# A change to a kernel

A Trainium2 kernel in raw Bass. Each change is traced through the code before it is run; then its result is given, and at the end why.

## The inputs

From the reference program:

~~~python
kernel_name = 'mk_macaron_d1_jaxref_r8_9af496'
~~~

The reference program's inputs, by name, type and shape:

~~~text
L0_attn_x: float32 [16, 256, 128]
L0_attn_W_in: float32 [256, 128]
L0_attn_conv_w: float32 [128, 1, 5]
L0_attn_conv_b: float32 [128]
L0_attn_a_param: float32 [128]
L0_attn_W_out: float32 [128, 128]
L0_attn_ln_w: float32 [128]
L0_attn_ln_b: float32 [128]
L0_ffn_router_weight: float32 [32, 128]
L0_ffn_router_bias: float32 [32]
L0_ffn_gate_w: float32 [32, 64, 128]
L0_ffn_up_w: float32 [32, 64, 128]
L0_ffn_down_w: float32 [32, 128, 64]
L0_ffn_shared_gate_w: float32 [128, 128]
L0_ffn_shared_up_w: float32 [128, 128]
L0_ffn_shared_down_w: float32 [128, 128]
~~~

## The kernel

This version passes the check below. Parts that the changes do not touch are left out, as marked.

~~~python
from contextlib import ExitStack
import concourse.bass as bass
from concourse import mybir
F32 = mybir.dt.float32
F32R = mybir.dt.float32r
ALU = mybir.AluOpType
ACT = mybir.ActivationFunctionType
AX = mybir.AxisListType
P = 128
SEQS, SEQ = 16, 256
BLK = 512
NBLK = SEQS * SEQ // BLK
TT = BLK // P
SB = BLK // SEQ
E, I = 32, 64
NPAIR = E * I // P
NT = NPAIR + 1
NG, PG = 4, E // 4
GTOP, TOP = 2, 4
SCALE = 2.5
K = 5
PADK = K // 2
EPS = 1e-5
FAR, GONE = -2.0e38, -3.0e38
# ... lines 25 to 33 left out
WIN_G, WIN_V, WOUT, WROUTER = 0, 1, 2, 3
class Steps:
    def __init__(self, engine, sem, base):
        self.engine, self.sem, self.base, self.n = engine, sem, base, 0
    def done(self, instruction):
        instruction.then_inc(self.sem, 1)
        self.n += 1
    def wait(self):
        self.engine.wait_ge(self.sem, self.base + self.n)
def macaron_kernel(nc, x, W_in, conv_w, conv_b, a_param, W_out, ln_w, ln_b, router_w, router_b,
# ... lines 44 to 46 left out
    with ExitStack() as ctx:
# ... lines 48 to 58 left out
        side_td = side[:, :].rearrange("p (t d) -> p t d", t=TT)
# ... lines 60 to 69 left out
        hold = sb("hold", [P, 1])
        beat_at = sb("beat_at", [P, NG, NG])
        bias_b = sb("bias_b", [P, E])
        lnw_b = sb("lnw_b", [P, P])
# ... lines 74 to 87 left out
        LN = (1, 2, 3, 4)
        stats = {k: sb(f"stats{k}", [P, TT, 6]) for k in LN}
# ... lines 90 to 94 left out
        normed = {k: sb(f"normed{k}", [P, TT, P]) for k in LN}
        xT_hi = {k: sb(f"xT_hi{k}", [P, BLK], F32R) for k in (1, 2, 4)}
        xT_lo = {k: sb(f"xT_lo{k}", [P, BLK], F32R) for k in (1, 2, 4)}
        x_ln = sb("x_ln", [P, TT, P])
        x_res = sb("x_res", [P, TT, P])
        x1 = sb("x1", [P, TT, P])
        x1_b = sb("x1_b", [P, TT, P])
        x2 = sb("x2", [P, TT, P])
        x2_kept = sb("x2_kept", [P, TT, P])
        x3 = sb("x3", [P, TT, P])
# ... lines 105 to 107 left out
        conv = [sb("conv0", [P, SB, SEQ]), sb("conv1", [P, SB, SEQ])]
# ... lines 109 to 112 left out
        res = sb("res", [P, TT, P])
        scaled = sb("scaled", [P, TT, P])
# ... lines 115 to 117 left out
        logit_silu = sb("logit_silu", [P, TT, E])
        logit_inv = sb("logit_inv", [P, TT, E])
        score = sb("score", [P, TT, E])
        biased = sb("biased", [P, TT, E])
        hi4 = sb("hi4", [P, TT * NG, 4])
        lo4 = sb("lo4", [P, TT * NG, 4])
        hi2 = sb("hi2", [P, TT * NG, 2])
        lo2a = sb("lo2a", [P, TT * NG, 2])
        lo2b = sb("lo2b", [P, TT * NG, 2])
        lo2 = sb("lo2", [P, TT * NG, 2])
        hi1 = sb("hi1", [P, TT * NG, 1])
        lo1a = sb("lo1a", [P, TT * NG, 1])
        lo1b = sb("lo1b", [P, TT * NG, 1])
        lo1 = sb("lo1", [P, TT * NG, 1])
        gsum = sb("gsum", [P, TT, NG])
        gdiff = sb("gdiff", [P, TT, NG * NG])
        beats = sb("beats", [P, TT * NG, NG])
        grank = sb("grank", [P, TT * NG])
        gmask = sb("gmask", [P, TT * NG])
        masked0 = sb("masked0", [P, TT, E])
        masked = sb("masked", [P, TT, E + TOP])
        top8 = sb("top8", [P, TT, 8])
        replaced = sb("replaced", [P, TT, E + TOP])
        chosen = sb("chosen", [P, TT, E])
        wsum = sb("wsum", [P, TT])
        wsum_e = sb("wsum_e", [P, TT])
        winv = sb("winv", [P, TT])
        weight = sb("weight", [P, TT, E])
        w_tok = sb("w_tok", [P, TT, P], F32R)
# ... lines 147 to 166 left out
        ffn_added = {k: sem(f"ffn_added{k}") for k in (1, 4)}
        ln_stats = {k: sem(f"ln_stats{k}") for k in LN}
        ln_scale = {k: sem(f"ln_scale{k}") for k in LN}
        ln_normed = {k: sem(f"ln_normed{k}") for k in LN}
# ... lines 171 to 176 left out
        logit_silu_done = {k: sem(f"logit_silu_done{k}") for k in (1, 4)}
        route = {k: sem(f"route{k}") for k in (1, 4)}
        route_transposed = {k: sem(f"route_transposed{k}") for k in (1, 4)}
        wT_done = {k: sem(f"wT_done{k}") for k in (1, 4)}
        x_ln_loaded = sem("x_ln_loaded")
        x_res_loaded = sem("x_res_loaded")
# ... lines 183 to 186 left out
        mix = sem("mix")
        y_hi_done = sem("y_hi_done")
        y_lo_done = sem("y_lo_done")
        mix_out_ready = sem("mix_out_ready")
        res_done = sem("res_done")
        x1_b_done = sem("x1_b_done")
        scaled_done = sem("scaled_done")
# ... lines 194 to 210 stand in the diff
        block = ctx.enter_context(nc.Block())
        setup_banks = [gate_ps[0], gate_ps[1], up_ps[0], up_ps[1]]
        def setup_bank(n):
            return setup_banks[n % len(setup_banks)][:, :]
        def is_block(b, n):
            return isinstance(b, int) and b == n
        def ffns_before(k, b):
            if k == 1:
                return 0 if is_block(b, 0) else b * 2 - 1
            return b * 2 + (1 if is_block(b, NBLK - 1) else 2)
        def first_tile(k, b):
            return ffns_before(k, b) * NT
        def first_pair(k, b):
            return ffns_before(k, b) * NPAIR
        def start_parity(k, b):
            if k == 1:
                return 0 if is_block(b, 0) else NT % 2
            return NT % 2 if is_block(b, NBLK - 1) else 0
# ... lines 229 to 231 left out
        def _(sp):
            def load_x_ln(b):
                if not is_block(b, 0):
                    sp.wait_ge(ln_normed[1], b)
                sp.dma_start(x_ln[:, :, :], x_blk[b]).then_inc(x_ln_loaded, 16)
            def load_x_res(b):
                if not is_block(b, 0):
                    sp.wait_ge(ffn_added[1], b)
                sp.dma_start(x_res[:, :, :], x_blk[b]).then_inc(x_res_loaded, 16)
            def store(b):
                sp.wait_ge(ffn_added[4], b + 1)
                sp.dma_start(out_blk[b], x3[:, :, :]).then_inc(stored, 16)
# ... lines 244 to 248 left out
            sp.dma_start(raw[0:E, WROUTER, :], router_w).then_inc(raw_loaded[0], 16)
# ... lines 250 to 274 left out
            sp.wait_ge(stored, 16 * NBLK)
        @block.gpsimd
        def _(pool):
            pool.dma_start(bias_b[:, :], router_b.partition_broadcast(P)).then_inc(vec_loaded, 16)
            pool.dma_start(lnw_b[:, :], ln_w.partition_broadcast(P)).then_inc(vec_loaded, 16)
            pool.dma_start(lnb_b[:, :], ln_b.partition_broadcast(P)).then_inc(vec_loaded, 16)
            pool.dma_start(taps[:, :], conv_w.rearrange("d o k -> d (o k)")).then_inc(vec_loaded, 16)
            pool.dma_start(cbias[:, :], conv_b.unsqueeze(1)).then_inc(vec_loaded, 16)
            pool.dma_start(a_raw[:, :], a_param.unsqueeze(1)).then_inc(vec_loaded, 16)
# ... lines 284 to 287 left out
            const.wait()
# ... lines 289 to 291 left out
            const.done(nc.gpsimd.affine_select(
                out=beat_at[:, :, :], in_=zeros[:, 0:NG * NG].rearrange("p (g h) -> p g h", g=NG),
                fill=1e-37, compare_op=ALU.is_gt, base=0, pattern=[[1, NG], [-1, NG]], channel_multiplier=0))
            spread = [[-2, NPAIR], [-1, 2], [0, I]]
            as_rows = lambda t: t[:, :, :].rearrange("p n (e i) -> p n e i", e=2)
            const.done(nc.gpsimd.affine_select(out=as_rows(pick_half), in_=zeros[:, :].rearrange("p (e i) -> p e i", e=2).unsqueeze(1)
                                               .broadcast_to([P, NPAIR, 2, I]), fill=1.0,
                                               compare_op=ALU.not_equal, base=0,
                                               pattern=spread, channel_multiplier=1))
            const.wait()
            const.done(nc.gpsimd.affine_select(out=as_rows(pick), in_=as_rows(pick_half), fill=1.0,
                                               compare_op=ALU.not_equal, base=-E,
                                               pattern=spread, channel_multiplier=1))
            assert const.n == 7
            def hidden_low(k, b, j):
# ... lines 307 to 309 left out
                nc.gpsimd.tensor_tensor(hid_lo[s][:, :], hid[s][:, :], hid_hi[s][:, :].bitcast(F32),
                                        ALU.subtract).then_inc(hid_lo_done, 1)
            def norm_scale(k, b):
                st = Steps(pool, ln_scale[k], b * 4)
                pool.wait_ge(ln_stats[k], b * 2 + 2)
                st.done(nc.gpsimd.tensor_tensor(neg_mean[k][:, :], zeros[:, 0:TT], meanvar[k][:, :, 0],
                                                ALU.subtract))
                st.done(nc.gpsimd.tensor_tensor(var_eps[k][:, :], meanvar[k][:, :, 1], eps[:, :], ALU.add))
                st.wait()
                st.done(nc.gpsimd.tensor_tensor(rstd[k][:, :], var_eps[k][:, :], neg_half[:, :], ALU.pow))
                st.wait()
                st.done(nc.gpsimd.tensor_tensor(shift[k][:, :], neg_mean[k][:, :], rstd[k][:, :], ALU.mult))
            def ffn1_unit(i, main=True, tail=True):
# ... lines 323 to 333 stand in the diff
                        hidden_low(1, i, j)
            def ffn2_unit(i, main=True, chain=True, prepare=True):
                for j in range(NT):
                    if chain and j == AT2["norm 2"]:
                        norm_scale(2, i)
                    if chain and j == AT2["add ln_b"]:
                        bc = lnb_b[:, :].unsqueeze(1).broadcast_to([P, TT, P])
                        nc.gpsimd.tensor_tensor(x1_b[:, :, :], x1[:, :, :], bc, ALU.add).then_inc(x1_b_done, 1)
                    if chain and j == AT2["y low"]:
                        pool.wait_ge(y_hi_done, i + 1)
                        nc.gpsimd.tensor_tensor(y_lo[:, :], y[:, :], y_hi[:, :].bitcast(F32),
                                                ALU.subtract).then_inc(y_lo_done, 1)
                    if prepare and j == AT2["norm 1"]:
                        norm_scale(1, i + 1)
                    if main:
# ... lines 349 to 351 left out
            ffn1_unit(0, tail=False)
            ffn2_unit(0, main=False)
# ... lines 354 to 359 left out
            ffn2_unit(NBLK - 1, prepare=False)
            ffn1_unit(NBLK, main=False)
            ffn2_unit(NBLK, chain=False, prepare=False)
        @block.scalar
        def _(act):
# ... lines 365 to 375 left out
            def hidden_high(k, b, j):
# ... lines 377 to 379 left out
                last = n - ring_before(j)
                if not (isinstance(last, int) and last < 0):
                    act.wait_ge(down_done, last + 1)
# ... lines 383 to 395 left out
            def silu_logits(k, b):
                act.wait_ge(route[k], b * ROUTE + 2)
                nc.scalar.activation(logit_silu[:, :, :], logit[:, :, :], ACT.Silu)\
                  .then_inc(logit_silu_done[k], 1)
            def wT_copy(k, b):
                act.wait_ge(route_transposed[k], b + 1)
                nc.scalar.activation(wT[k][:, :], side[:, :], ACT.Copy).then_inc(wT_done[k], 1)
            def normalise(k, b, src):
                act.wait_ge(ln_scale[k], b * 4 + 4)
                for t in range(TT):
                    last = nc.scalar.activation(normed[k][:, t, :], src[:, t, :], ACT.Identity,
                                                bias=shift[k][:, t:t + 1], scale=rstd[k][:, t:t + 1])
                last.then_inc(ln_normed[k], 1)
# ... lines 409 to 411 left out
            def ffn1_unit(i, main=True, tail=True, output=True):
                before = (4, i - 2) if output else None
                for j in range(NT):
                    if main:
                        tile(1, i, j, before)
                    if output and j == AT1["copy ffn"]:
                        ffn_copy(4, i - 2)
                    if tail and j == AT1["normalise 3"]:
                        normalise(3, i - 1, res)
                    if tail and j == AT1["normalise 4"]:
                        normalise(4, i - 1, x2)
                    if tail and j == AT1["keep x2"]:
                        if output:
                            act.wait_ge(ffn_added[4], i - 1)
                        nc.scalar.activation(x2_kept[:, :, :], x2[:, :, :], ACT.Copy).then_inc(x2_kept_done, 1)
                    if tail and j == AT1["xT high 4"]:
                        xT_high(4, i - 1)
                    if tail and j == AT1["copy logits"]:
# ... lines 430 to 441 stand in the diff
                        normalise(1, i + 1, x_ln)
                    if prepare and j == AT2["xT high 1"]:
                        xT_high(1, i + 1)
                    if chain and j == AT2["copy ffn"]:
                        ffn_copy(1, i)
                    if prepare and j == AT2["copy logits"]:
                        copy_logits(1, i + 1)
                    if prepare and j == AT2["silu logits"]:
                        silu_logits(1, i + 1)
                    if chain and j == AT2["normalise 2"]:
                        normalise(2, i, x1)
                    if chain and j == AT2["xT high 2"]:
                        xT_high(2, i)
                    if chain and j == AT2["tanh gate"]:
                        act.wait_ge(mix_gate_ready, i + 1)
                        nc.scalar.activation(gate_t[:, :], side[:, :], ACT.Tanh, scale=0.5)\
                          .then_inc(mix_gate_done, 1)
                    if chain and j == AT2["copy value"]:
# ... lines 460 to 463 left out
                    if prepare and j == AT2["copy weights"]:
                        wT_copy(1, i + 1)
                    if chain and j == AT2["y high"]:
# ... lines 467 to 470 left out
            for n in range(NBATCH):
                weight_high(n)
                if n == 0:
                    normalise(1, 0, x_ln)
# ... lines 475 to 496 left out
        def _(dve):
            V = nc.vector
            def weight_low(n):
                dve.wait_ge(w_hi_done, n + 1)
                V.tensor_tensor(wt_lo[:, 4 * n:4 * n + 4, :].rearrange("p n c -> p (n c)"), setup_bank(n),
                                wt_hi[:, 4 * n:4 * n + 4, :].rearrange("p n c -> p (n c)").bitcast(F32),
                                ALU.subtract).then_inc(w_lo_done, 1)
            def weigh_tile(k, b, j):
# ... lines 505 to 508 left out
                V.tensor_tensor(weighted[s][:, :], silu_sb[s][:, :], wb_ps[j % 2][:, :], ALU.mult)\
                 .then_inc(weighted_done, 1)
            def hidden_tile(k, b, j):
# ... lines 512 to 514 left out
                if j < NPAIR:
# ... lines 516 to 518 left out
                last = n - ring_before(j)
                if not (isinstance(last, int) and last < 0):
                    dve.wait_ge(hid_lo_done, last + 1)
                factor = weighted[s] if j < NPAIR else silu_sb[s]
                V.tensor_tensor(hid[j % RING][:, :], factor[:, :], up_ps[s][:, :], ALU.mult).then_inc(hid_done, 1)
            def norm_stats(k, b, src):
                for t in range(TT):
                    last = V.bn_stats(stats[k][:, t, :], src[:, t, :])
                last.then_inc(ln_stats[k], 1)
                dve.wait_ge(ln_stats[k], b * 2 + 1)
                V.memset(hold[:, :], 0.0)
                for t in range(TT):
                    last = V.bn_aggr(meanvar[k][:, t, :], stats[k][:, t, :])
                last.then_inc(ln_stats[k], 1)
            def xT_low(k, b):
                dve.wait_ge(xT_hi_done[k], b + 1)
                V.tensor_tensor(xT_lo[k][:, :], side[:, :], xT_hi[k][:, :].bitcast(F32), ALU.subtract)\
                 .then_inc(xT_lo_done[k], 1)
            def route_logits(k, b, st):
                dve.wait_ge(logits_ready[k], b + 1)
                st.done(V.tensor_scalar(tiny[:, :, :], side_te, -1e-9, 1e-8, ALU.is_ge, ALU.mult))
                st.wait()
# ... lines 541 to 627 stand in the diff
                    dve.wait_ge(mix_val_done, i + 1)
                    st.done(V.tensor_scalar(conv[0][:, :, :], src, taps_half[:, 0:1], cbias_half[:, 0:1],
                                            ALU.mult, ALU.add))
                else:
# ... lines 632 to 643 stand in the diff
                st.done(V.tensor_tensor_scan(y[:, :], decay[:, :], gated[:, :], 0.0, ALU.mult, ALU.add))
                assert st.n == MIX
            def ffn_add(k, b, residual, dst):
# ... lines 647 to 734 stand in the diff
            const.done(V.memset(masked[:, :, :], FAR))
            const.done(V.memset(ones[:, :], 1.0))
            const.done(V.memset(w_tok[:, :, :].bitcast(F32), 0.0))
            dve.wait_ge(x_ln_loaded, 16)
            norm_stats(1, 0, x_ln)
            dve.wait_ge(vec_loaded, 16 * 6)
            const.done(V.tensor_scalar(taps_half[:, :], taps[:, :], 0.5, None, ALU.mult))
            const.done(V.tensor_scalar(cbias_half[:, :], cbias[:, :], 0.5, None, ALU.mult))
            dve.wait_ge(a_done, 1)
            const.wait()
            const.done(V.tensor_scalar(decay[:, :], ones[:, :], a_tanh[:, 0:1], None, ALU.mult))
            const.wait()
            const.done(V.memset(decay[:, :].rearrange("p (s t) -> p s t", s=SB)[:, :, 0:1], 0.0))
            const.wait()
            first = Steps(dve, route[1], 0)
            for n in range(NBATCH):
                weight_low(n)
                if n == 1:
                    xT_low(1, 0)
# ... lines 754 to 765 stand in the diff
            ffn2_unit(0, main=False)
            ffn1_unit(1, output=False)
            ffn2_unit(1)
            with dve.Fori(2, NBLK - 2) as i:
                ffn1_unit(i)
                ffn2_unit(i)
            ffn1_unit(NBLK - 2)
            ffn2_unit(NBLK - 2)
            ffn1_unit(NBLK - 1)
            ffn2_unit(NBLK - 1, prepare=False)
            ffn1_unit(NBLK, main=False)
            ffn2_unit(NBLK, chain=False, prepare=False)
            dve.wait_ge(stored, 16 * (NBLK - 1))
            ffn_add(4, NBLK - 1, x2_kept, x3)
        @block.tensor
        def _(pe):
# ... lines 782 to 785 left out
            def weights(n):
# ... lines 787 to 789 left out
                for t in range(4):
                    if 4 * n + t <= down_tile(NPAIR):
                        last = nc.tensor.transpose(setup_bank(n)[:, t * P:(t + 1) * P], raw[:, 4 * n + t, :],
                                                   ident[:, :])
                    else:
                        last = nc.tensor.transpose(setup_bank(n)[:, t * P:(t + 1) * P], raw[:, WROUTER, :],
                                                   ident[:, :])
                last.then_inc(w_transposed, 1)
            def spread_weights(k, b, j):
                r = first_pair(k, b) + j
                if not (isinstance(r, int) and r < 2):
                    pe.wait_ge(weighted_done, r - 1)
                nc.tensor.matmul(wb_ps[j % 2][:, :], pick[:, j, :], wT[k][:, :], start=True, stop=True)\
                  .then_inc(wb_ready, 1)
            def up_tiles(k, b, j):
                n = first_tile(k, b) + j
                s = (start_parity(k, b) + j) % 2
                late = not (isinstance(n, int) and n < 2)
                if late:
                    pe.wait_ge(silu_done, n - 1)
# ... lines 810 to 818 stand in the diff
                product(up_ps[s][:, :], wt_hi[:, u, :], xT_hi[k][:, :], xT_lo[k][:, :], wt_lo[:, u, :],
                        True, True).then_inc(up_ready, 1)
            def down(k, b, j):
                n = first_tile(k, b) + j
                s = j % RING
                w = down_tile(j)
                if j == 0:
                    if k == 4:
                        pe.wait_ge(ffn_copied[1], b + 2 if not is_block(b, NBLK - 1) else b + 1)
                    elif not is_block(b, 0):
                        if is_block(b, 1):
# ... lines 830 to 838 left out
            def transpose4(src, done):
                for t in range(TT):
                    last = nc.tensor.transpose(side[:, t * P:(t + 1) * P], src(t), ident[:, :])
                last.then_inc(done, 1)
            def transpose_norm(k, b):
                pe.wait_ge(ln_normed[k], b + 1)
                transpose4(lambda t: normed[k][:, t, :], xn_transposed[k])
# ... lines 846 to 848 left out
            def router(k, b):
# ... lines 850 to 855 left out
            def transpose_route(k, b):
                pe.wait_ge(route[k], b * ROUTE + ROUTE)
                transpose4(lambda t: w_tok[:, t, :].bitcast(F32), route_transposed[k])
            def mixer_out(b):
                for t in range(TT):
# ... lines 861 to 863 left out
                    last = nc.tensor.matmul(side[:, rows], y_lo[:, rows], wt_hi[:, WOUT, :],
                                            start=False, stop=True)
                last.then_inc(mix_out_ready, 1)
            def ffn1_unit(i, main=True, tail=True, output=True):
                if main:
                    pe.wait_ge(xT_lo_done[1], i + 1)
                for j in range(NT):
                    if main:
# ... lines 872 to 874 left out
                        elif output:
                            down(4, i - 2, NT - LAG + j)
                    if tail and j == AT1["mixer out"]:
                        if is_block(i, NBLK):
# ... lines 879 to 883 left out
                    if output and j == AT1["transpose ffn"]:
                        pe.wait_ge(res_done, i)
                        transpose_ffn(4, i - 2)
                    if tail and j == AT1["transpose 4"]:
                        if output:
                            pe.wait_ge(ffn_added[4], i - 1)
                        else:
                            pe.wait_ge(res_done, i)
                        transpose_norm(4, i - 1)
                    if tail and j == AT1["router"]:
# ... lines 894 to 901 stand in the diff
                for j in range(NT):
                    if main:
                        up_tiles(4, i - 1, j)
                        if j >= LAG:
                            down(4, i - 1, j - LAG)
                        elif chain:
# ... lines 908 to 913 stand in the diff
                        else:
                            pe.wait_ge(wT_done[1], 1)
                        transpose_norm(1, i + 1)
                    if prepare and j == AT2["router"]:
                        router(1, i + 1)
                    if prepare and j == AT2["transpose logits"]:
                        transpose_logits(1, i + 1)
                    if chain and j == AT2["transpose ffn"]:
                        if prepare:
                            pe.wait_ge(route[1], (i + 1) * ROUTE + LOGITS_READ)
# ... lines 924 to 926 left out
                    if chain and j == AT2["transpose 2"]:
                        pe.wait_ge(ffn_added[1], i + 1)
                        transpose_norm(2, i)
                    if chain and j == AT2["mixer gate"]:
# ... lines 931 to 933 left out
                    if chain and j == AT2["mixer value"]:
# ... lines 935 to 937 left out
                    if prepare and j == AT2["transpose weights"]:
# ... lines 939 to 942 left out
            weights(0)
            weights(1)
# ... lines 945 to 969 left out
            pe.wait_ge(ffn_added[4], NBLK - 1)
# ... lines 971 to 989 left out
~~~

## The check

Each version is built for the chip and then run in the instruction-level simulator with its race detector on. The run must end, and the outputs must be finite and agree with the reference within bounds. A version can fail by a data race, a semaphore race, a deadlock, NaN or inf, wrong values, a read of memory that it has not written, or a refusal by the build. The simulator fills memory that was never written with NaN and refuses most reads of bytes that still belong to an earlier tile.

## Change 1, to the kernel above

~~~diff
--- before.py
+++ after.py
@@ -194,17 +194,18 @@
         x2_done = sem("x2_done")
         x2_kept_done = sem("x2_kept_done")
         stored = sem("stored")
-        AT1 = {"mixer out": 0, "mixer sum": 0, "norm 3": 1, "normalise 3": 2, "scale 3": 3, "x2": 4,
-               "copy ffn": 2, "transpose ffn": 5, "add ffn": 5,
-               "norm 4": 5, "normalise 4": 6, "keep x2": 7, "transpose 4": 8, "xT high 4": 8, "xT low 4": 8,
-               "router": 9, "copy logits": 9, "transpose logits": 10, "logits": 10, "silu logits": 11,
-               "route": 11, "transpose weights": 16, "copy weights": 16}
-        AT2 = {"norm 1": 0, "normalise 1": 0, "transpose 1": 1, "xT high 1": 1, "xT low 1": 1,
-               "router": 2, "copy logits": 2, "transpose logits": 3, "logits": 3, "silu logits": 4, "route": 5,
-               "copy ffn": 2, "transpose ffn": 5, "add ffn": 5, "norm 2": 6, "normalise 2": 7,
-               "add ln_b": 8, "transpose 2": 8, "xT high 2": 8, "xT low 2": 9, "mixer gate": 10, "tanh gate": 10,
-               "mixer value": 11, "copy value": 11, "conv": 12, "transpose weights": 12, "copy weights": 12,
-               "y high": 14, "y low": 15, "stats 1": 14}
+        AT1 = {"mixer out": 0, "mixer sum": 0.5, "stats 3": 1, "norm 3": 2, "normalise 3": 3, "scale 3": 4,
+               "x2": 4.5, "stats 4": 5, "norm 4": 5, "normalise 4": 6, "keep x2": 9, "transpose 4": 8,
+               "xT high 4": 8, "xT low 4": 8.5, "router": 9, "copy logits": 9, "transpose logits": 10,
+               "logits": 10.5, "silu logits": 11, "route": 11.5,
+               "copy ffn": 2, "transpose ffn": 4, "add ffn": 6}
+        AT2 = {"norm 1": 0, "normalise 1": 0, "transpose 1": 1, "xT high 1": 1, "xT low 1": 1.5,
+               "router": 2, "copy logits": 2, "transpose logits": 3, "logits": 3.5, "silu logits": 4, "route": 6,
+               "copy ffn": 2, "transpose ffn": 4, "add ffn": 4.5, "stats 2": 5, "norm 2": 5, "normalise 2": 6,
+               "add ln_b": 9, "transpose 2": 7, "xT high 2": 7, "xT low 2": 8, "mixer gate": 9, "tanh gate": 9,
+               "mixer value": 10, "copy value": 10, "conv": 11, "transpose weights": 13, "copy weights": 13,
+               "y high": 14, "y low": 14, "stats 1": 15}
+        PARTS = 11
         ROUTE = 32
         LOGITS_READ = 2
         MIX = K + 2
@@ -323,11 +324,6 @@
                 for j in range(NT):
                     if tail and j == AT1["norm 3"]:
                         norm_scale(3, i - 1)
-                    if tail and j == AT1["scale 3"]:
-                        pool.wait_ge(ln_normed[3], i)
-                        bc = lnw_b[:, :].unsqueeze(1).broadcast_to([P, TT, P])
-                        nc.gpsimd.tensor_tensor(scaled[:, :, :], normed[3][:, :, :], bc, ALU.mult)\
-                          .then_inc(scaled_done, 1)
                     if tail and j == AT1["norm 4"]:
                         norm_scale(4, i - 1)
                     if main:
@@ -430,12 +426,12 @@
                         copy_logits(4, i - 1)
                     if tail and j == AT1["silu logits"]:
                         silu_logits(4, i - 1)
-                    if tail and j == AT1["copy weights"]:
-                        wT_copy(4, i - 1)
             def ffn2_unit(i, main=True, chain=True, prepare=True):
                 for j in range(NT):
                     if main:
                         tile(4, i - 1, j, (1, i) if chain else None)
+                        if j == 0:
+                            wT_copy(4, i - 1)
                     elif j == 0:
                         hidden_high(1, i, NT - 1)
                     if prepare and j == AT2["normalise 1"]:
@@ -541,87 +537,94 @@
                 st.done(V.tensor_tensor(logit[:, :, :], tiny[:, :, :], side_te, ALU.add))
                 st.wait()
                 st.done(V.reciprocal(logit_inv[:, :, :], logit[:, :, :]))
-            def route_scores(k, b, st):
-                dve.wait_ge(logit_silu_done[k], b + 1)
-                st.wait()
-                st.done(V.tensor_tensor(score[:, :, :], logit_silu[:, :, :], logit_inv[:, :, :], ALU.mult))
-                st.wait()
-                st.done(V.tensor_tensor(biased[:, :, :], score[:, :, :],
-                                        bias_b[:, :].unsqueeze(1).broadcast_to([P, TT, E]), ALU.add))
-                st.wait()
-                g8 = biased[:, :, :].rearrange("p t (g c) -> p (t g) c", g=NG)
-                st.done(V.tensor_tensor(hi4[:, :, :], g8[:, :, 0:4], g8[:, :, 4:8], ALU.max))
-                st.done(V.tensor_tensor(lo4[:, :, :], g8[:, :, 0:4], g8[:, :, 4:8], ALU.min))
-            def route_merge(st):
-                st.wait()
-                st.done(V.tensor_tensor(hi2[:, :, :], hi4[:, :, 0:2], hi4[:, :, 2:4], ALU.max))
-                st.done(V.tensor_tensor(lo2a[:, :, :], hi4[:, :, 0:2], hi4[:, :, 2:4], ALU.min))
-                st.done(V.tensor_tensor(lo2b[:, :, :], lo4[:, :, 0:2], lo4[:, :, 2:4], ALU.max))
-                st.wait()
-                st.done(V.tensor_tensor(lo2[:, :, :], lo2a[:, :, :], lo2b[:, :, :], ALU.max))
-                st.wait()
-                st.done(V.tensor_tensor(hi1[:, :, :], hi2[:, :, 0:1], hi2[:, :, 1:2], ALU.max))
-                st.done(V.tensor_tensor(lo1a[:, :, :], hi2[:, :, 0:1], hi2[:, :, 1:2], ALU.min))
-                st.done(V.tensor_tensor(lo1b[:, :, :], lo2[:, :, 0:1], lo2[:, :, 1:2], ALU.max))
-                st.wait()
-                st.done(V.tensor_tensor(lo1[:, :, :], lo1a[:, :, :], lo1b[:, :, :], ALU.max))
-                st.wait()
-                st.done(V.tensor_tensor(gsum[:, :, :].rearrange("p t g -> p (t g)").unsqueeze(2),
-                                        hi1[:, :, :], lo1[:, :, :], ALU.add))
-            def route_groups(st):
-                st.wait()
-                for t in range(TT):
-                    last = V.tensor_tensor(gdiff[:, t, :].rearrange("p (g h) -> p g h", g=NG),
-                                           gsum[:, t, :].unsqueeze(1).broadcast_to([P, NG, NG]),
-                                           gsum[:, t, :].unsqueeze(2).broadcast_to([P, NG, NG]), ALU.subtract)
-                st.done(last)
-                st.wait()
-                st.done(V.tensor_tensor(beats[:, :, :].rearrange("p (t g) h -> p t (g h)", t=TT), gdiff[:, :, :],
-                                        beat_at[:, :, :].rearrange("p g h -> p (g h)").unsqueeze(1)
-                                        .broadcast_to([P, TT, NG * NG]), ALU.is_ge))
-                st.wait()
-                st.done(V.tensor_reduce(grank[:, :], beats[:, :, :], AX.X, ALU.add))
-                st.wait()
-                st.done(V.tensor_scalar(gmask[:, :], grank[:, :], float(GTOP), None, ALU.is_lt))
-                st.wait()
-                st.done(V.tensor_tensor(masked0[:, :, :].rearrange("p t (g c) -> p (t g) c", g=NG),
-                                        biased[:, :, :].rearrange("p t (g c) -> p (t g) c", g=NG),
-                                        gmask[:, :].unsqueeze(2).broadcast_to([P, TT * NG, PG]), ALU.mult))
-                st.wait()
-                st.done(V.tensor_scalar(masked[:, :, 0:E], masked0[:, :, :], 0.0, None, ALU.add))
-            def route_top(st):
-                st.wait()
-                V.memset(hold[:, :], 0.0)
-                for t in range(TT):
-                    last = V.max(top8[:, t, :], masked[:, t, 0:E])
-                st.done(last)
-                st.wait()
-                st.done(V.memset(top8[:, :, TOP:8], FAR))
-                st.wait()
-                V.memset(hold[:, :], 0.0)
-                for t in range(TT):
-                    last = V.match_replace(replaced[:, t, :], top8[:, t, :], masked[:, t, :], GONE)
-                st.done(last)
-                st.wait()
-                st.done(V.scalar_tensor_tensor(chosen[:, :, :], replaced[:, :, 0:E], (FAR + GONE) / 2,
-                                               score[:, :, :], ALU.is_lt, ALU.mult))
-                st.wait()
-                st.done(V.tensor_reduce(wsum[:, :], chosen[:, :, :], AX.X, ALU.add))
-            def route_weights(k, b, st):
-                st.wait()
-                st.done(V.tensor_scalar(wsum_e[:, :], wsum[:, :], 1e-20, None, ALU.add))
-                st.wait()
-                st.done(V.reciprocal(winv[:, :], wsum_e[:, :]))
-                st.wait()
-                st.done(V.scalar_tensor_tensor(weight[:, :, :], chosen[:, :, :], SCALE,
-                                               winv[:, :].unsqueeze(2).broadcast_to([P, TT, E]), ALU.mult, ALU.mult))
-                st.wait()
-                st.done(V.tensor_copy(w_tok[:, :, 0:E], weight[:, :, :]))
-                st.wait()
-                st.done(V.tensor_tensor(w_tok[:, :, E:2 * E], weight[:, :, :], w_tok[:, :, 0:E].bitcast(F32),
-                                        ALU.subtract))
-            def route_end(st):
-                assert st.n == ROUTE
+            def route_part(k, b, st, part):
+                if part == 0:
+                    dve.wait_ge(logit_silu_done[k], b + 1)
+                    st.wait()
+                    st.done(V.tensor_tensor(score[:, :, :], logit_silu[:, :, :], logit_inv[:, :, :], ALU.mult))
+                    st.wait()
+                    st.done(V.tensor_tensor(biased[:, :, :], score[:, :, :],
+                                            bias_b[:, :].unsqueeze(1).broadcast_to([P, TT, E]), ALU.add))
+                if part == 1:
+                    st.wait()
+                    g8 = biased[:, :, :].rearrange("p t (g c) -> p (t g) c", g=NG)
+                    st.done(V.tensor_tensor(hi4[:, :, :], g8[:, :, 0:4], g8[:, :, 4:8], ALU.max))
+                    st.done(V.tensor_tensor(lo4[:, :, :], g8[:, :, 0:4], g8[:, :, 4:8], ALU.min))
+                    st.wait()
+                    st.done(V.tensor_tensor(hi2[:, :, :], hi4[:, :, 0:2], hi4[:, :, 2:4], ALU.max))
+                    st.done(V.tensor_tensor(lo2a[:, :, :], hi4[:, :, 0:2], hi4[:, :, 2:4], ALU.min))
+                    st.done(V.tensor_tensor(lo2b[:, :, :], lo4[:, :, 0:2], lo4[:, :, 2:4], ALU.max))
+                if part == 2:
+                    st.wait()
+                    st.done(V.tensor_tensor(lo2[:, :, :], lo2a[:, :, :], lo2b[:, :, :], ALU.max))
+                    st.done(V.tensor_tensor(hi1[:, :, :], hi2[:, :, 0:1], hi2[:, :, 1:2], ALU.max))
+                    st.done(V.tensor_tensor(lo1a[:, :, :], hi2[:, :, 0:1], hi2[:, :, 1:2], ALU.min))
+                    st.wait()
+                    st.done(V.tensor_tensor(lo1b[:, :, :], lo2[:, :, 0:1], lo2[:, :, 1:2], ALU.max))
+                if part == 3:
+                    st.wait()
+                    st.done(V.tensor_tensor(lo1[:, :, :], lo1a[:, :, :], lo1b[:, :, :], ALU.max))
+                    st.wait()
+                    st.done(V.tensor_tensor(gsum[:, :, :].rearrange("p t g -> p (t g)").unsqueeze(2),
+                                            hi1[:, :, :], lo1[:, :, :], ALU.add))
+                if part == 4:
+                    st.wait()
+                    for t in range(TT):
+                        last = V.tensor_tensor(gdiff[:, t, :].rearrange("p (g h) -> p g h", g=NG),
+                                               gsum[:, t, :].unsqueeze(1).broadcast_to([P, NG, NG]),
+                                               gsum[:, t, :].unsqueeze(2).broadcast_to([P, NG, NG]), ALU.subtract)
+                    st.done(last)
+                    st.wait()
+                    st.done(V.tensor_tensor(beats[:, :, :].rearrange("p (t g) h -> p t (g h)", t=TT), gdiff[:, :, :],
+                                            beat_at[:, :, :].rearrange("p g h -> p (g h)").unsqueeze(1)
+                                            .broadcast_to([P, TT, NG * NG]), ALU.is_ge))
+                if part == 5:
+                    st.wait()
+                    st.done(V.tensor_reduce(grank[:, :], beats[:, :, :], AX.X, ALU.add))
+                    st.wait()
+                    st.done(V.tensor_scalar(gmask[:, :], grank[:, :], float(GTOP), None, ALU.is_lt))
+                if part == 6:
+                    st.wait()
+                    st.done(V.tensor_tensor(masked0[:, :, :].rearrange("p t (g c) -> p (t g) c", g=NG),
+                                            biased[:, :, :].rearrange("p t (g c) -> p (t g) c", g=NG),
+                                            gmask[:, :].unsqueeze(2).broadcast_to([P, TT * NG, PG]), ALU.mult))
+                    st.wait()
+                    st.done(V.tensor_scalar(masked[:, :, 0:E], masked0[:, :, :], 0.0, None, ALU.add))
+                if part == 7:
+                    st.wait()
+                    V.memset(hold[:, :], 0.0)
+                    for t in range(TT):
+                        last = V.max(top8[:, t, :], masked[:, t, 0:E])
+                    st.done(last)
+                if part == 8:
+                    st.wait()
+                    st.done(V.memset(top8[:, :, TOP:8], FAR))
+                    st.wait()
+                    V.memset(hold[:, :], 0.0)
+                    for t in range(TT):
+                        last = V.match_replace(replaced[:, t, :], top8[:, t, :], masked[:, t, :], GONE)
+                    st.done(last)
+                if part == 9:
+                    st.wait()
+                    st.done(V.scalar_tensor_tensor(chosen[:, :, :], replaced[:, :, 0:E], (FAR + GONE) / 2,
+                                                   score[:, :, :], ALU.is_lt, ALU.mult))
+                    st.wait()
+                    st.done(V.tensor_reduce(wsum[:, :], chosen[:, :, :], AX.X, ALU.add))
+                    st.wait()
+                    st.done(V.tensor_scalar(wsum_e[:, :], wsum[:, :], 1e-20, None, ALU.add))
+                if part == 10:
+                    st.wait()
+                    st.done(V.reciprocal(winv[:, :], wsum_e[:, :]))
+                    st.wait()
+                    st.done(V.scalar_tensor_tensor(weight[:, :, :], chosen[:, :, :], SCALE,
+                                                   winv[:, :].unsqueeze(2).broadcast_to([P, TT, E]),
+                                                   ALU.mult, ALU.mult))
+                    st.wait()
+                    st.done(V.tensor_copy(w_tok[:, :, 0:E], weight[:, :, :]))
+                    st.wait()
+                    st.done(V.tensor_tensor(w_tok[:, :, E:2 * E], weight[:, :, :], w_tok[:, :, 0:E].bitcast(F32),
+                                            ALU.subtract))
+                    assert st.n == ROUTE
             def conv_tap(i, st, t):
                 src = val_pad[:, :, t:t + SEQ]
                 if t == 0:
@@ -632,12 +635,13 @@
                     st.wait()
                     st.done(V.scalar_tensor_tensor(conv[t % 2][:, :, :], src, taps_half[:, t:t + 1],
                                                    conv[(t + 1) % 2][:, :, :], ALU.mult, ALU.add))
-            def recur(i, st):
+            def gate_value(i, st):
                 dve.wait_ge(mix_gate_done, i + 1)
                 st.wait()
                 st.done(V.scalar_tensor_tensor(gated[:, :].rearrange("p (s t) -> p s t", s=SB),
                                                gate_t[:, :].rearrange("p (s t) -> p s t", s=SB), 1.0,
                                                conv[(K - 1) % 2][:, :, :], ALU.add, ALU.mult))
+            def recur(i, st):
                 st.wait()
                 if not is_block(i, 0):
                     dve.wait_ge(y_lo_done, i)
@@ -647,88 +651,83 @@
                 dve.wait_ge(ffn_transposed[k], b + 1)
                 V.scalar_tensor_tensor(dst[:, :, :], side_td, 0.5, residual[:, :, :], ALU.mult, ALU.add)\
                  .then_inc(ffn_added[k], 1)
+            def beside_ffn1(i, at, st, tail, output):
+                if tail and at == AT1["mixer sum"]:
+                    dve.wait_ge(mix_out_ready, i)
+                    V.tensor_tensor(res[:, :, :], side_td, normed[2][:, :, :], ALU.add).then_inc(res_done, 1)
+                if tail and at == AT1["stats 3"]:
+                    dve.wait_ge(res_done, i)
+                    norm_stats(3, i - 1, res)
+                if tail and at == AT1["scale 3"]:
+                    dve.wait_ge(ln_normed[3], i)
+                    V.tensor_tensor(scaled[:, :, :], normed[3][:, :, :],
+                                    lnw_b[:, :].unsqueeze(1).broadcast_to([P, TT, P]), ALU.mult)\
+                     .then_inc(scaled_done, 1)
+                if tail and at == AT1["x2"]:
+                    dve.wait_ge(x1_b_done, i)
+                    dve.wait_ge(scaled_done, i)
+                    if not is_block(i, 1):
+                        dve.wait_ge(x2_kept_done, i - 1)
+                    V.tensor_tensor(x2[:, :, :], scaled[:, :, :], x1_b[:, :, :], ALU.add).then_inc(x2_done, 1)
+                if tail and at == AT1["stats 4"]:
+                    dve.wait_ge(x2_done, i)
+                    norm_stats(4, i - 1, x2)
+                if output and at == AT1["add ffn"]:
+                    if not is_block(i, 2):
+                        dve.wait_ge(stored, (i - 2) * 16)
+                    ffn_add(4, i - 2, x2_kept, x3)
+                if tail and at == AT1["xT low 4"]:
+                    xT_low(4, i - 1)
+                if tail and at == AT1["logits"]:
+                    route_logits(4, i - 1, st)
+                for part in range(PARTS):
+                    if tail and at == AT1["route"] + part / 2:
+                        route_part(4, i - 1, st, part)
+            def beside_ffn2(i, at, st, mx, chain, prepare):
+                if prepare and at == AT2["xT low 1"]:
+                    xT_low(1, i + 1)
+                if prepare and at == AT2["logits"]:
+                    route_logits(1, i + 1, st)
+                if chain and at == AT2["add ffn"]:
+                    dve.wait_ge(x_res_loaded, i * 16 + 16)
+                    ffn_add(1, i, x_res, x1)
+                if chain and at == AT2["stats 2"]:
+                    dve.wait_ge(ffn_added[1], i + 1)
+                    norm_stats(2, i, x1)
+                for part in range(PARTS):
+                    if prepare and at == AT2["route"] + part / 2:
+                        route_part(1, i + 1, st, part)
+                if chain and at == AT2["xT low 2"]:
+                    xT_low(2, i)
+                for t in range(K):
+                    if chain and at == AT2["conv"] + t / 2:
+                        conv_tap(i, mx, t)
+                if chain and at == AT2["conv"] + K / 2:
+                    gate_value(i, mx)
+                if chain and at == AT2["conv"] + (K + 1) / 2:
+                    recur(i, mx)
+                if chain and at == AT2["stats 1"] and not (isinstance(i, int) and i > NBLK - 3):
+                    dve.wait_ge(x_ln_loaded, i * 16 + 48)
+                    norm_stats(1, i + 2, x_ln)
             def ffn1_unit(i, main=True, tail=True, output=True):
                 st = Steps(dve, route[4], (i - 1) * ROUTE) if tail else None
                 for j in range(NT):
                     if main and j < NPAIR:
                         weigh_tile(1, i, j)
-                    if tail and j == AT1["route"] + 1:
-                        route_merge(st)
-                    if tail and j == AT1["route"] + 3:
-                        route_weights(4, i - 1, st)
-                        route_end(st)
+                    beside_ffn1(i, j, st, tail, output)
                     if main:
                         hidden_tile(1, i, j)
-                    if tail and j == AT1["mixer sum"]:
-                        dve.wait_ge(mix_out_ready, i)
-                        V.tensor_tensor(res[:, :, :], side_td, normed[2][:, :, :], ALU.add).then_inc(res_done, 1)
-                        dve.wait_ge(res_done, i)
-                        norm_stats(3, i - 1, res)
-                    if tail and j == AT1["x2"]:
-                        dve.wait_ge(scaled_done, i)
-                        dve.wait_ge(x1_b_done, i)
-                        if not is_block(i, 1):
-                            dve.wait_ge(x2_kept_done, i - 1)
-                        V.tensor_tensor(x2[:, :, :], scaled[:, :, :], x1_b[:, :, :], ALU.add).then_inc(x2_done, 1)
-                        dve.wait_ge(x2_done, i)
-                        norm_stats(4, i - 1, x2)
-                    if output and j == AT1["add ffn"]:
-                        if not is_block(i, 2):
-                            dve.wait_ge(stored, (i - 2) * 16)
-                        ffn_add(4, i - 2, x2_kept, x3)
-                    if tail and j == AT1["xT low 4"]:
-                        xT_low(4, i - 1)
-                    if tail and j == AT1["logits"]:
-                        route_logits(4, i - 1, st)
-                    if tail and j == AT1["route"]:
-                        route_scores(4, i - 1, st)
-                    if tail and j == AT1["route"] + 1:
-                        route_groups(st)
-                    if tail and j == AT1["route"] + 2:
-                        route_top(st)
+                    beside_ffn1(i, j + 0.5, st, tail, output)
             def ffn2_unit(i, main=True, chain=True, prepare=True):
                 st = Steps(dve, route[1], (i + 1) * ROUTE) if prepare else None
                 mx = Steps(dve, mix, i * MIX) if chain else None
                 for j in range(NT):
                     if main and j < NPAIR:
                         weigh_tile(4, i - 1, j)
-                    if prepare and j == AT2["route"] + 1:
-                        route_merge(st)
-                    if chain and j == AT2["conv"]:
-                        conv_tap(i, mx, 0)
-                        conv_tap(i, mx, 1)
-                    if chain and j == AT2["conv"] + 1:
-                        conv_tap(i, mx, 4)
-                    if prepare and j == AT2["route"] + 3:
-                        route_weights(1, i + 1, st)
-                        route_end(st)
+                    beside_ffn2(i, j, st, mx, chain, prepare)
                     if main:
                         hidden_tile(4, i - 1, j)
-                    if prepare and j == AT2["xT low 1"]:
-                        xT_low(1, i + 1)
-                    if prepare and j == AT2["logits"]:
-                        route_logits(1, i + 1, st)
-                    if chain and j == AT2["add ffn"]:
-                        dve.wait_ge(x_res_loaded, i * 16 + 16)
-                        ffn_add(1, i, x_res, x1)
-                        dve.wait_ge(ffn_added[1], i + 1)
-                        norm_stats(2, i, x1)
-                    if prepare and j == AT2["route"]:
-                        route_scores(1, i + 1, st)
-                    if prepare and j == AT2["route"] + 1:
-                        route_groups(st)
-                    if prepare and j == AT2["route"] + 2:
-                        route_top(st)
-                    if chain and j == AT2["xT low 2"]:
-                        xT_low(2, i)
-                    if chain and j == AT2["conv"]:
-                        conv_tap(i, mx, 2)
-                        conv_tap(i, mx, 3)
-                    if chain and j == AT2["conv"] + 1:
-                        recur(i, mx)
-                    if chain and j == AT2["stats 1"] and not (isinstance(i, int) and i > NBLK - 3):
-                        dve.wait_ge(x_ln_loaded, i * 16 + 48)
-                        norm_stats(1, i + 2, x_ln)
+                    beside_ffn2(i, j + 0.5, st, mx, chain, prepare)
             const = Steps(dve, dve_const, 0)
             const.done(V.memset(raw[:, WROUTER, :], 0.0))
             const.done(V.memset(val_pad[:, :, :], 0.0))
@@ -754,12 +753,8 @@
                 if n == 3:
                     route_logits(1, 0, first)
                 if n == 4:
-                    route_scores(1, 0, first)
-                    route_merge(first)
-                    route_groups(first)
-                    route_top(first)
-                    route_weights(1, 0, first)
-                    route_end(first)
+                    for part in range(PARTS):
+                        route_part(1, 0, first, part)
             dve.wait_ge(x_ln_loaded, 32)
             norm_stats(1, 1, x_ln)
             ffn1_unit(0, tail=False, output=False)
@@ -810,9 +805,10 @@
                 g, u = gate_tile(j), up_tile(j)
                 product(gate_ps[s][:, :], wt_hi[:, g, :], xT_hi[k][:, :], xT_lo[k][:, :], wt_lo[:, g, :],
                         True, True).then_inc(gate_ready, 1)
-                if j == 0:
+                if j == 1:
                     pe.wait_ge(wT_done[k], b + 1)
-                if j < NPAIR:
+                    spread_weights(k, b, 0)
+                if 0 < j < NPAIR:
                     spread_weights(k, b, j)
                 if late:
                     pe.wait_ge(hid_done, n - 1)
@@ -894,8 +890,6 @@
                         router(4, i - 1)
                     if tail and j == AT1["transpose logits"]:
                         transpose_logits(4, i - 1)
-                    if tail and j == AT1["transpose weights"]:
-                        transpose_route(4, i - 1)
             def ffn2_unit(i, main=True, chain=True, prepare=True):
                 if main:
                     pe.wait_ge(xT_lo_done[4], i)
@@ -908,6 +902,8 @@
                             down(1, i, NT - LAG + j)
                     elif j < LAG:
                         down(1, i, NT - LAG + j)
+                    if main and j == 0:
+                        transpose_route(4, i - 1)
                     if prepare and j == AT2["transpose 1"]:
                         if main:
                             pe.wait_ge(wT_done[4], i)
~~~

### Trace

**Step 1. Hunks in order.**
- AT1 and AT2: new positions, some of them halves. `PARTS = 11` is new. AT1 loses "transpose weights" and "copy weights".
- Pool: the `scaled` multiply leaves `ffn1_unit`.
- ACT: `wT_copy(4, i - 1)` moves to `ffn2_unit`, after `tile` at j = 0.
- DVE: routing becomes `route_part` 0 to 10 (route, w_tok, scratch). `recur` is split into `gate_value` and `recur` (gated, y, mix).
- DVE: `beside_ffn1` and `beside_ffn2` run at j and j + 0.5. DVE now writes `scaled`.
- DVE setup: the parts run in a loop at n == 4.
- PE `up_tiles`: the wT_done wait and spread 0 move from j = 0 to j = 1 (wb_ps, wb_ready).
- PE: `transpose_route(4, i - 1)` moves to ffn2 j = 0 (side).

**Step 2. Does every part run, and do the counts close?** NT = 17, so `at` runs 0 to 16.5. In AT1, 11.5 + part/2 ends at 16.5. In AT2, 6 + part/2 ends at 11. Halves are exact floats. The increments are 3 from `route_logits`, then 2, 5, 4, 2, 2, 2, 2, 1, 2, 3, 4 = 29, which makes 32 = ROUTE. The mixer has taps at 11, 11.5, 12, 12.5 and 13, the gate at 13.5 and the scan at 14: 7 = MIX. `assert st.n == ROUTE` holds.

**Step 3. Does a part read something not yet complete?** The Trainium skill (VectorE, the DRAIN) says same-engine read-after-write needs a semaphore.
- Part 2 waits, then issues lo2 (from lo2a and lo2b), hi1 and lo1a (from hi2). It waits again before lo1b reads lo2.
- Part 3 waits before lo1 and again before gsum.
- Parts 4 to 6 wait at each link.
- Parts 7 and 8 keep wait, `hold` memset, loop.
- Parts 9 and 10 wait before each reader.
- `gate_value` and `recur` each begin by waiting on `st`.

No link is missing.

**Step 4. `scaled` on DVE.** Operands are SBUF at partition 0. lnw_b arrives under vec_loaded, and DVE waits `16 * 6` in setup. normed[3] is covered by `dve.wait_ge(ln_normed[3], i)`, and the x2 add by `dve.wait_ge(scaled_done, i)`. Pool no longer waits for ln_normed[3], so could it rewrite shift[3] under ACT? For the next block Pool waits on ln_stats[3], which DVE increments after it waited on the former ln_normed[3]. The same chain protects normed[3] itself: ACT waits ln_scale[3], Pool waits ln_stats[3], and DVE already observed scaled_done. That order is transitive but complete.

**Step 5. Spread 0 at j = 1: can DVE and PE lock?** DVE `weigh_tile(…, 0)` needs wb_ready from PE j = 1. Let F be the unit's first tile.
- PE at j = 0 waits silu_done ≥ F - 1 and hid_done ≥ F - 1, both satisfied by the previous unit.
- At j = 1 it waits silu_done ≥ F, issues the gate, waits wT_done, spreads 0 and 1, and only then waits hid_done ≥ F.
- hid_done ≥ F is the previous unit's tile 16, hidden before DVE enters this unit.
- Spread 1 waits weighted_done ≥ first pair, again the previous unit's.
- Spread 0 waits for one fewer, which covers pair 14, the last reader of wb_ps[0].

The r order stays 0, 1, 2, and j = 16 spreads nothing. No cycle.

**Step 6. `transpose_route(4, i - 1)` at ffn2 j = 0.**
- PE waits route[4] ≥ i·32. DVE reaches that at ffn1 16.5, with no dependence on ffn2.
- ACT does tile 0, whose gate PE issued first, then waits route_transposed.
- The PE `down` in front uses tile NT - LAG. Its low half comes from Pool after ACT's high half, which comes no later than ACT's tile 0. So wT_copy stands behind everything PE needs.
- Side: `route_logits` read it before route reached 32, so the overwrite is ordered. The next writer, transpose 1 at j = 1, waits `wT_done[4], i`.
- w_tok: the next DVE write is ffn2 at 11, after wb_ready made possible by this transpose.

The last unit, ffn2_unit(NBLK, chain=False, prepare=False), has main true, so transpose and copy both occur. ffn2_unit(0, main=False) has neither.

**Step 7. What did the removed j = 0 wait also protect?** In ffn1, `mixer out` is at j = 0 and writes side. Formerly `up_tiles(1, i, 0)` waited wT_done[1] just before, which showed that ACT had copied wT out of side. That wait is now at j = 1. Could mixer out overwrite side during the copy? ACT issues wT_copy(1) at AT2 13 and y high at 14. mixer_out needs y_hi and y_lo as operands, and y_lo follows y_hi_done. ScalarE is a strict FIFO by the Trainium skill (PSUM, engine versus sequencer instructions), and the kernel covers the four activations in `normalise` with only the last increment. So a PE wait on y_hi or y_lo covers the copy. The exact waits (lines 879 to 883 and 861 to 863) are left out, but y_lo is a true operand here.

**Step 8. The remaining ffn1 chain with new positions.**
- DVE res at 0.5, stats 3 at 1; Pool norm 3 at 2; ACT normalise 3 after tile 3; DVE scale at 4, x2 at 4.5, stats 4 at 5.
- Pool norm 4 at 5: DVE's stats precede hidden tile 5, and Pool has finished low 4. ACT normalise 4 at 6.
- PE transpose ffn at 4 waits res_done; DVE add at 6; PE transpose 4 at 8 waits ffn_added[4].
- xT low at 8.5, router at 9, logits at 10.5, silu at 11, route at 11.5.
- keep x2 at 9 waits for the add at 6. The next x2 write waits x2_kept_done.

Each wait points backwards or to an instruction ahead of the dependent tile.

**Step 9. The ffn2 chain.**
- xT low 1 at 1.5, router 2, logits 3.5, silu 4. PE transpose ffn at 4 waits LOGITS_READ, already reached at 3.5.
- Add at 4.5, stats 2 at 5, Pool norm 2 at 5, ACT normalise 2 at 6, PE transpose 2 at 7 after ffn_added[1]. xT low 2 at 8, mixer gate 9, value 10, conv 11.
- Route ends at 11, before transpose weights at 13.
- Scan at DVE 14.0 precedes hidden tile 14. ACT y high follows tile 14, which needs only hidden 13. Pool y low at 14 precedes its own low 14, which nothing before it needs.
- `add ln_b` at 9 reads x1 after ln_stats[2]; x2 waits x1_b_done. Stats 1 at 15 precedes Pool's norm 1 in the next ffn2.

**Step 10. Names.** Removed AT1 keys have no reader left: both uses are deleted in the diff. The first block's parts loop at n == 4 gives 3 + 29 = 32.

**Step 11. Weighing.** No fault was found. The riskiest new access is mixer_out's write of side without the earlier wT_done wait. It is closed by the ACT order of copy weights at 13 before `"y high": 14`, subject to omitted wait lines. A smaller risk is the one-tile delay of spread 0, closed because the waits before it need only earlier work, and it stands before the j = 2 wait for hid_done ≥ F + 1. The forecast is a pass.

Verdict before the run: it passes the check (chance of passing: 82 in 100).

### Result

The version passed the check.

## Why change 1 passed

A near version deadlocked:

~~~text
DeadlockException: Deadlock detected!
simulate(): machine quiescent with 37 timeline(s) still parked — deadlock:
  core 0 I-2418: parked on SemWait { wait: SyncWait { sync_type: semaphore, id: 121, ant_name: Some("wb_ready"), wait_mode: sem_ge_imm, wait_value: Some(33), wait_reg: None }, receive_overhead_ns: 7 }
  core 0 I-259: parked on SemWait { wait: SyncWait { sync_type: semaphore, id: 127, ant_name: Some("hid_hi_done"), wait_mode: sem_ge_imm, wait_value: Some(35), wait_reg: None }, receive_overhead_ns: 35 }
[cut]
~~~

From that version to this one:

~~~diff
--- before.py
+++ after.py
@@ -206,5 +206,5 @@
                "mixer value": 10, "copy value": 10, "conv": 11, "transpose weights": 13, "copy weights": 13,
                "y high": 14, "y low": 14, "stats 1": 15}
-        PARTS = 12
+        PARTS = 11
         ROUTE = 32
         LOGITS_READ = 2
@@ -620,5 +620,4 @@
                                                    winv[:, :].unsqueeze(2).broadcast_to([P, TT, E]),
                                                    ALU.mult, ALU.mult))
-                if part == PARTS - 1:
                     st.wait()
                     st.done(V.tensor_copy(w_tok[:, :, 0:E], weight[:, :, :]))
~~~

One place where this schedule can break is the end of the routing chain in `beside_ffn1`. The guard `at == AT1["route"] + part / 2` drops a part silently if its position is never visited. NT is 17, so `at` stops at 16.5. With `"route": 11.5` and `PARTS = 11`, part 10 lands on 11.5 + 5 = 16.5, the last slot. `route[4]` then gains 3 + 29 = 32 per block, which is `ROUTE`.

In the near version `PARTS = 12` puts the `w_tok` copy and subtract in part 11, at 17, which ffn1 never visits. `route[4]` stops at 30, and `assert st.n == ROUTE` appears to sit inside the skipped part, so nothing objects at build. PE's `transpose_route(4, 0)` at j = 0 of `ffn2_unit(1)` waits for 32, likely one of the cut entries.

The printed waits fit this. Two ffn1 units give 16 + 16 = 32 `wb_ready` increments, and the 33rd is spread 0 at j = 1, behind the stuck PE. `hid_hi_done` 35 is the first tile after 17 + 17 = 34.

The rule comes from the code: every part needs a visited slot, because a later wait needs its increments.

The trace in hindsight. The forecast was right. Step 2 decided it: it placed the last part at 16.5, the last slot, and summed the increments to 32. Step 6 used the same fact, that DVE reaches the count before PE's new wait in ffn2. Step 7 rested partly on left-out lines for PE's `y_lo` wait, as it said. Steps 8 and 9 lean on left-out lines for the mixer gate, mixer value and `tile`. The pass settles those doubts for the simulator only; the chip was not run. Step 2 did not say how thin the margin is: one more half slot in ffn1 falls off the end.

To carry over. When work is spread over loop positions by an equality guard such as `at == start + part / 2`, compute the last part's position in every loop against the last visited value, and check that the semaphore total is reached before the wait that needs it. An assert placed inside a guarded part does not show that the part ran.
